# A change to a kernel

A Trainium2 kernel in raw Bass. Each change is traced through the code before it is run; then its result is given, and at the end why.

## The inputs

From the reference program:

~~~python
kernel_name = 'mk_decoder_postln_d1_seqx_r4_51a430'
~~~

The reference program's inputs, by name, type and shape:

~~~text
x: float32 [4, 1024, 256]
ctx_1024: float32 [4, 154, 256]
L0_attn_W_in: float32 [1024, 256]
L0_attn_conv_w: float32 [512, 1, 4]
L0_attn_conv_b: float32 [512]
L0_attn_W_x: float32 [33, 512]
L0_attn_A_log: float32 [512, 16]
L0_attn_D_param: float32 [512]
L0_attn_W_dt: float32 [512, 1]
L0_attn_b_dt: float32 [512]
L0_attn_W_out: float32 [256, 512]
L0_xattn_Wq: float32 [256, 16, 16]
L0_xattn_Wk: float32 [256, 16, 16]
L0_xattn_Wv: float32 [256, 16, 16]
L0_xattn_bq: float32 [16, 16]
L0_xattn_bk: float32 [16, 16]
L0_xattn_bv: float32 [16, 16]
L0_xattn_Wo: float32 [16, 16, 256]
L0_xattn_bo: float32 [256]
L0_ffn_gate_W: float32 [256, 4]
L0_ffn_gate_b: float32 [4]
L0_ffn_W1: float32 [4, 256, 256]
L0_ffn_b1: float32 [4, 256]
L0_ffn_g1: float32 [4, 256]
L0_ffn_be1: float32 [4, 256]
L0_ffn_W2: float32 [4, 256, 256]
L0_ffn_b2: float32 [4, 256]
L0_ffn_g2: float32 [4, 256]
L0_ffn_be2: float32 [4, 256]
~~~

## The kernel

This version passes the check below. Parts that the changes do not touch are left out, as marked.

~~~python
import concourse.bass as bass
from concourse import mybir
from contextlib import ExitStack
import numpy as np
F32 = mybir.dt.float32
BF16 = mybir.dt.bfloat16
ALU = mybir.AluOpType
ACT = mybir.ActivationFunctionType
AX = mybir.AxisListType
P = 128
BATCH, L, DM = 4, 1024, 256
DI, NS, TAPS = 512, 16, 4
CT = DI // P
KT = DM // P
HALF = 512
TT = L // P
TC = 256
HALO = TAPS - 1
CPB = L // TC
NCH = BATCH * CPB
CTT = TC // P
PARTS = 3
BC = 2 * NS
PROJ = PARTS * BC + 1
LN_EPS = 1e-5
PAR = {"A_log": (0, NS), "conv_w": (64, TAPS), "conv_b": (80, 1), "D": (84, 1), "W_dt": (88, 1), "b_dt": (92, 1)}
PAR_COLS = 96
NL = L // HALF
NH, HD, S = 16, 16, 154
BLK = 32
HG = P // BLK
G = NH // HG
SM = P
# ... lines 34 to 40 stand in the diff
        def sem(name):
# ... lines 42 to 48 stand in the diff
        negA = sb("negA", [P, CT * NS])
        diag_D = sb("diag_D", [P, CT, P])
        sel_bc_sb = sb("sel_bc_sb", [PARTS * BC, NS, P], BF16)
# ... lines 52 to 61 stand in the diff
        c_bc = sb("c_bc", [P, 2, NS, TC])
        decay = sb("decay", [P, RING, CT, TC])
        state = sb("state", [P, RING, CT, TC])
        state_c = sb("state_c", [P, RING, CT, TC])
        carry = sb("carry", [P, NS, CT])
# ... lines 67 to 73 stand in the diff
        var = sb("var", [P, CTT])
        lnv = sb("lnv", [P, CTT])
        rstd = sb("rstd", [P, CTT])
# ... lines 77 to 92 stand in the diff
        s_cb = [[sem(f"s_cb{q}{h}") for h in range(2)] for q in range(2)]
        s_x1 = [sem(f"s_x1{q}") for q in range(2)]
        s_cst = sem("s_cst")
# ... lines 96 to 104 stand in the diff
        s_projc = sem("s_projc")
        s_split = sem("s_split")
        s_step = sem("s_step")
        s_abs = sem("s_abs")
        s_sp = sem("s_sp")
        s_dt = sem("s_dt")
        s_u = sem("s_u")
# ... lines 112 to 115 left out
        s_carry = sem("s_carry")
# ... lines 117 to 122 stand in the diff
        s_mv = sem("s_mv")
# ... lines 124 to 126 left out
        def at(i, per, more=0):
            b, r = i
            return r * per + more if b is None else b * (CPB * per) + (r * per + more)
        def shift(i, n):
            return (i[0], i[1] + n)
        def is_first(i):
            return i[0] is None and i[1] == 0
# ... lines 134 to 137 left out
        def tokens(i, more=0, count=TC):
# ... lines 139 to 149 left out
        def _(sp):
# ... lines 151 to 158 left out
            def load_c(k):
# ... lines 160 to 164 left out
                sp.wait_ge(s_y, count)
                for h in range(2):
                    n = NS // 2
                    sp.dma_start(c_bc[:, q, h * n:(h + 1) * n, :],
                                 c_dram[bass.ds(at(k, NS, h * n), n), :].partition_broadcast(P)).then_inc(s_cb[q][h], 16)
# ... lines 170 to 176 stand in the diff
                if settle:
                    store_x1(shift(i, -2))
                    sp.wait_ge(s_x1[i[1] % 2], loads(shift(i, -2)))
                    load_res(i)
            def store_x1(k):
# ... lines 182 to 190 stand in the diff
            sp.dma_start(ident_sb[:, :], ident).then_inc(s_const, 16)
            sp.dma_start(w_out_sb[:, :, :], w_out.rearrange("(k p) n -> p k n", p=P)).then_inc(s_const, 16)
# ... lines 193 to 196 left out
            for dst, src in ahead:
                sp.dma_start(dst, src).then_inc(s_ahead, 16)
            turns(sp, turn)
            store_x1((None, NCH - 2))
            store_x1((None, NCH - 1))
            sp.wait_ge(s_x1[0], 16 * NCH // 2)
# ... lines 203 to 235 stand in the diff
                last.then_inc(s_proj, 1)
            def step_row(k):
# ... lines 238 to 252 stand in the diff
                nc.tensor.matmul(w_ps[:, 0:DM], ident_sb[:, :], res[:, k[1] % 2, t, :], start=False, stop=True)\
# ... lines 254 to 260 stand in the diff
            def add_state(i, n):
# ... lines 262 to 285 stand in the diff
                    elif prepare:
# ... lines 287 to 289 left out
                    elif finish:
                        add_state(last, NS + n - LAG)
                    for place, what in work:
# ... lines 293 to 339 stand in the diff
                nc.scalar.activation(parts[:, k[1] % 2, :], w_ps[0:PARTS * BC, 0:TC], ACT.Copy).then_inc(s_projc, 1)
            def terms(k, j):
                if j == 0:
                    act.wait_ge(s_step, at(k, 1, 1))
                nc.scalar.activation(dt_sb[:, k[1] % 2, j, :], w_ps[:, 0:TC], ACT.Abs,
                                     scale=col("W_dt", j), bias=col("b_dt", j)).then_inc(s_abs, 1)
                nc.scalar.activation(relu[:, j, :], w_ps[:, 0:TC], ACT.Relu,
                                     scale=col("W_dt", j), bias=col("b_dt", j)).then_inc(s_abs, 1)
            def softplus(k):
# ... lines 349 to 357 stand in the diff
            def normalise(k):
                act.wait_ge(s_nw, at(k, 7, 7))
                for t in range(CTT):
                    tile = res[:, k[1] % 2, t, :]
                    nc.scalar.activation(tile, tile, ACT.Identity, scale=rstd[:, t:t + 1],
                                         bias=shift_sb[:, t:t + 1]).then_inc(s_norm, 1)
            def guess(k):
                act.wait_ge(s_nw, at(k, 7, 1))
                nc.scalar.activation(lnv[:, :], var[:, :], ACT.Ln).then_inc(s_ln, 1)
                act.wait_ge(s_ln, at(k, 2, 1))
                nc.scalar.activation(rstd[:, :], lnv[:, :], ACT.Exp, scale=-0.5).then_inc(s_ln, 1)
            def step(i, n):
                for j in range(CT):
                    if j == 0:
                        if n == 0:
                            act.wait_ge(s_dt, at(i, 1, 1))
                        act.wait_ge(s_scan, at(i, NS * CT, n * CT + CT))
                        if n >= RING or not is_first(i):
                            nc.scalar.activation(carry[:, (n - RING) % NS, :], state[:, n % RING, :, TC - 1],
                                                 ACT.Copy).then_inc(s_carry, 1)
# ... lines 378 to 395 stand in the diff
                        if place == n:
# ... lines 397 to 422 stand in the diff
                q = k[1] % 2
                pool.wait_ge(s_sp, at(k, 2, 2))
                nc.gpsimd.tensor_tensor(dt_sb[:, q, :, :], dt_sb[:, q, :, :], relu[:, :, :], ALU.add).then_inc(s_dt, 1)
            def make_u(k):
# ... lines 427 to 436 stand in the diff
                nc.gpsimd.tensor_tensor(mean[:, :], stats[:, :, 1], stats[:, :, 4], ALU.add).then_inc(s_mv, 1)
                nc.gpsimd.tensor_tensor(newt[:, :], stats[:, :, 1], stats[:, :, 4], ALU.subtract).then_inc(s_mv, 1)
                nc.gpsimd.tensor_tensor(var[:, :], stats[:, :, 2], stats[:, :, 5], ALU.add).then_inc(s_mv, 1)
# ... lines 440 to 448 left out
            def newton(k):
# ... lines 450 to 456 left out
                nc.gpsimd.tensor_tensor(newt[:, :], one_half, newt[:, :], ALU.subtract).then_inc(s_nw, 1)
                pool.wait_ge(s_nw, at(k, 7, 5))
                nc.gpsimd.tensor_tensor(rstd[:, :], rstd[:, :], newt[:, :], ALU.mult).then_inc(s_nw, 1)
# ... lines 460 to 473 stand in the diff
                    pool.wait_ge(s_scan, at(i, NS * CT, (RING + n + 1) * CT))
                    pool.wait_ge(s_sum, at(i, NS, n + 1))
                    nc.gpsimd.tensor_tensor(state_c[:, n % RING, :, :], state[:, n % RING, :, :],
# ... lines 477 to 481 left out
            for c, value in enumerate((0.5, 1.5, 1.0 / DM, LN_EPS, -0.5)):
                nc.gpsimd.memset(coef[:, c, :], value).then_inc(s_coef, 1)
            half, one_half, per_dm, eps, minus_half = (coef[:, c, :] for c in range(5))
# ... lines 485 to 536 stand in the diff
                nc.vector.bn_stats(stats[:, t, :], res[:, q, t, :]).then_inc(s_st, 1)
# ... lines 538 to 561 left out
            def step(i, n, prepare, between):
# ... lines 563 to 568 left out
                elif prepare:
                    make_bu(shift(i, 1), 0, 0)
                between(4 * n + 2)
# ... lines 572 to 589 stand in the diff
                            what()
                for n in range(NS):
# ... lines 592 to 627 stand in the diff
        def sb(name, shape, dt=F32):
            return ctx.enter_context(nc.sbuf_tensor(name, shape, dt))
        def sem(name):
# ... lines 631 to 637 stand in the diff
        xa = sb("xa", [P, TT, DM])
        xt = sb("xt", [P, TT, DM])
        x1T = sb("x1T_sb", [P, KT, L])
        xT = sb("xT2_sb", [P, KT, L])
# ... lines 642 to 674 left out
        s_const = sem("a_const")
        s_prep = sem("a_prep")
        s_split = sem("a_split")
# ... lines 678 to 703 left out
        s_r = sem("a_r")
# ... lines 705 to 709 left out
        s_gate = sem("a_gate")
# ... lines 711 to 731 left out
# ... lines 732 to 738 stand in the diff
# ... lines 739 to 741 left out
        def _(sp):
            def load_x1(b, dst, ready):
                sp.dma_start(dst, x1[bass.ds(b * L, L), :].rearrange("(t p) n -> p t n", p=P)).then_inc(ready, 16)
            def load_ctx(b):
                sp.dma_start(ctx_sb[:, :, :], ctxT[:, bass.ds(b * S, S)].rearrange("(k p) n -> p k n", p=P)).then_inc(s_ctx, 16)
            load_ctx(0)
# ... lines 748 to 753 stand in the diff
                if more:
                    sp.wait_ge(s_xt, b * TRB + TRB)
                    load_x1(b + 1, stage, s_stage)
                    sp.wait_ge(s_kv, b * 3 + 3)
# ... lines 758 to 858 left out
                def project(t, groups):
                    for g in groups:
                        last = nc.tensor.matmul(ps[:, t % 4, 0:DM], oT[:, g, t * P:(t + 1) * P], wo_sb[:, g, :],
                                                start=g == 0, stop=g == G - 1)
                    if g == G - 1:
                        last.then_inc(s_proj, 1)
# ... lines 865 to 967 left out
            def guess(b, n):
                cols = TT if n in (0, NORMS - 1) else TG * E
                act.wait_ge(s_nw, b * NWB + 5 * n + 1)
                nc.scalar.activation(lnv[:, 0:cols], var[:, 0:cols], ACT.Ln).then_inc(s_ln, 1)
                act.wait_ge(s_ln, b * LNB + 2 * n + 1)
                nc.scalar.activation(rstd[:, 0:cols], lnv[:, 0:cols], ACT.Exp, scale=-0.5).then_inc(s_ln, 1)
# ... lines 974 to 1074 left out
        def _(dve):
# ... lines 1076 to 1091 left out
            def newton(b, n):
                cols, at = COUNTS[n], b * NWB + 5 * n
                v, r, w = var[:, 0:cols], rstd[:, 0:cols], newt[:, 0:cols]
                dve.wait_ge(s_ln, b * LNB + 2 * n + 2)
                nc.vector.tensor_tensor(w, r, r, ALU.mult).then_inc(s_nw, 1)
                dve.wait_ge(s_nw, at + 2)
                nc.vector.tensor_tensor(w, w, v, ALU.mult).then_inc(s_nw, 1)
                dve.wait_ge(s_nw, at + 3)
                nc.vector.tensor_scalar(w, w, -0.5, 1.5, ALU.mult, ALU.add).then_inc(s_nw, 1)
                dve.wait_ge(s_nw, at + 4)
                nc.vector.tensor_tensor(r, r, w, ALU.mult).then_inc(s_nw, 1)
                dve.wait_ge(s_nw, at + 5)
# ... lines 1104 to 1149 left out
            def normalise(n, scales, done):
                for i in range(TG):
                    for e in range(E):
                        c = i * E + e
                        tile = big[:, n, i, e * DM:(e + 1) * DM]
                        last = nc.vector.tensor_scalar(tile, tile, mean[:, c:c + 1], scales[:, c:c + 1],
                                                       ALU.subtract, ALU.mult)
                    last.then_inc(done, 1)
# ... lines 1158 to 1295 left out
            dve.wait_ge(s_split, 5)
            nc.vector.tensor_copy(brow[2 * BLK:3 * BLK, :], left[2 * BLK:3 * BLK, :]).then_inc(s_split, 1)
            dve.wait_ge(s_split, 6)
            maxima(0)
# ... lines 1300 to 1306 stand in the diff
    channels = lambda a: a.rearrange("(k p) n -> p k n", p=P)
    with ExitStack() as ctx:
        ident_sb = ctx.enter_context(nc.sbuf_tensor("ident_sb", [P, P], F32))
        s_ahead = ctx.enter_context(nc.semaphore("s_ahead"))
        w, ahead = {}, []
        for name, shape, source in (
                ("wq", [P, KT, G * P], channels(wq)), ("bqk", [P, 2 * G], bqk), ("wk", [P, KT, G * P], channels(wk)),
                ("wv", [P, KT, G * P], channels(wv)), ("bv", [P, G * P], bv.partition_broadcast(P)),
                ("swap", [P, P], swap), ("wo", [P, G, DM], channels(wo)), ("w1", [P, KT, E * DM], channels(w1)),
# ... lines 1316 to 1327 stand in the diff
    for q in range(PARTS):
        for n in range(NS):
            sel_bc[BC * q + n, n, :] = one
    sel_p = np.zeros((PROJ, P), np.float32)
    sel_p[PROJ - 1] = 1
    swap = np.zeros((P, P), np.float32)
# ... lines 1334 to 1337 left out
    ones3 = np.zeros((3 * BLK, P), np.uint16)
    ones3[0::BLK] = one
    before = np.tri(E, k=-1, dtype=np.float32).reshape(E * E)
    return dict(ident=np.eye(P, dtype=np.float32), sel_bc=sel_bc, sel_p=sel_p, swap=swap, ones3=ones3, before=before)
def _layout(inputs):
    f32 = np.float32
    attn = lambda n: np.asarray(inputs["L0_attn_" + n])
    xatt = lambda n: np.asarray(inputs["L0_xattn_" + n])
    ffn = lambda n: np.asarray(inputs["L0_ffn_" + n])
    per_channel = lambda a: a.reshape(CT, P, -1).transpose(1, 0, 2).reshape(P, -1)
    def heads(w, spare=0):
# ... lines 1349 to 1352 left out
        return o.reshape(w.shape[:-2] + (NH * BLK,))
    x = np.asarray(inputs["x"]).reshape(BATCH * L, DM)
    par = np.zeros((P, PAR_COLS), f32)
    par[:, 0:PAR_COLS] = np.concatenate([per_channel(attn(n)) for n in
                                         ("A_log", "conv_w", "conv_b", "D_param", "W_dt", "b_dt")], 1)
    w_x = attn("W_x").T
    wo = np.zeros((NH, BLK, DM), f32)
    wo[:, :HD] = xatt("Wo")
    wo[0, HD] = xatt("bo")
# ... lines 1362 to 1368 stand in the diff
        bqk=np.concatenate([heads(xatt("bq")).reshape(G, P).T, heads(xatt("bk"), 1).reshape(G, P).T], 1),
        bv=heads(xatt("bv"), HD),
        w1=ffn("W1").transpose(1, 0, 2).reshape(DM, E * DM), w2=ffn("W2").reshape(E * DM, DM),
# ... lines 1372 to 1378 stand in the diff
    from concourse.bass_utils import run_bass_kernel_spmd
# ... lines 1380 to 1382 left out
    for name in _ARGS:
        a = np.ascontiguousarray(data[name])
        arrays["in_" + name] = a
        args.append(nc.dram_tensor("in_" + name, a.shape, mybir.dt.from_np(a.dtype), kind="ExternalInput").ap())
# ... lines 1387 to 1390 left out
~~~

## The check

Each version is built for the chip and then run in the instruction-level simulator with its race detector on. The run must end, and the outputs must be finite and agree with the reference within bounds. A version can fail by a data race, a semaphore race, a deadlock, NaN or inf, wrong values, a read of memory that it has not written, or a refusal by the build. The simulator fills memory that was never written with NaN and refuses most reads of bytes that still belong to an earlier tile.

## Change 1, to the kernel above

~~~diff
--- before.py
+++ after.py
@@ -34,7 +34,7 @@
 SR = S - SM
 E = 4
 TG = 4
-def mamba_block(nc, x, xT, w_in, w_x, w_out, par, ident_sb, ident, sel_bc, sel_p, c_dram, x1, ahead, s_ahead):
+def mamba_block(nc, x, xT, w_in, cw, w_x, w_out, par, ident_sb, ident, sel_bc, sel_p, c_dram, x1, ahead, s_ahead):
     with ExitStack() as ctx:
         def sb(name, shape, dt=F32):
             return ctx.enter_context(nc.sbuf_tensor(name, shape, dt))
@@ -42,7 +42,8 @@
             return ctx.enter_context(nc.semaphore(name))
         RING = 4
         LAG = 2
-        w_in_sb = sb("w_in_sb", [P, KT, 2 * DI])
+        w_conv = sb("w_conv", [P, TAPS, KT, DI])
+        w_gate = sb("w_gate", [P, KT, DI])
         w_x_sb = sb("w_x_sb", [P, CT, PROJ])
         w_out_sb = sb("w_out_sb", [P, CT, DM])
         par_sb = sb("par_sb", [P, PAR_COLS])
@@ -52,10 +53,7 @@
         sel_p_sb = sb("sel_p_sb", [PROJ, P])
         xT_sb = sb("xT_sb", [P, 2, KT, HALO + TC])
         xs = sb("xs", [P, 2, CT, TC])
-        x_raw = sb("x_raw", [P, CT, HALO + TC])
-        tnh = sb("tnh", [P, CT, TC])
-        tnh_z = sb("tnh_z", [P, CT, TC])
-        gate = sb("gate", [P, 2, CT, TC])
+        gate = sb("gate", [P, 2, CTT, DI])
         relu = sb("relu", [P, CT, TC])
         dt_sb = sb("dt_sb", [P, 2, CT, TC])
         u_sb = sb("u_sb", [P, 2, CT, TC])
@@ -67,7 +65,9 @@
         rest = sb("rest", [PARTS * BC, TC])
         proj = sb("proj", [PROJ, 2, TC])
         parts = sb("parts", [PARTS * BC, 2, TC], BF16)
-        y_sb = sb("y_sb", [P, CT, TC])
+        yg = sb("yg", [P, CTT, DI])
+        y_sb = sb("y_sb", [P, CTT, DI])
+        zc = y_sb
         res = sb("res", [P, 2, CTT, DM])
         stats = sb("stats", [P, CTT, 6])
         mean = sb("mean", [P, CTT])
@@ -77,16 +77,20 @@
         newt = sb("newt", [P, CTT])
         shift_sb = sb("shift_sb", [P, CTT])
         coef = sb("coef", [P, 5, CTT])
+        w_conv_raw = state_c[:, 0, :, :].rearrange("p a b -> p (a b)").rearrange("p (k n) -> p k n", k=KT)
+        cw_sb = state_c[:, 1:3, :, :].rearrange("p r a b -> p (r a b)").rearrange("p (t n) -> p t n", t=TAPS)
         def bank(name, n=1):
             return ctx.enter_context(nc.psum_tensor(name, [P, n * HALF], F32))
         b_ps = [bank("b_ps0"), bank("b_ps1")]
         bu_ps = [bank(f"bu_ps{k}") for k in range(3)]
-        y_ps = bank("y_ps", 2)
+        y_ps = bank("y_ps", CTT)
         w_ps = bank("w_ps")
         def col(name, j, k=0):
             first, per = PAR[name]
             return par_sb[:, first + j * per + k:first + j * per + k + 1]
         s_in_w = sem("s_in_w")
+        s_gate_w = sem("s_gate_w")
+        s_wc = sem("s_wc")
         s_const = sem("s_const")
         s_xT = [sem(f"s_xT{q}") for q in range(2)]
         s_res = [sem(f"s_res{q}") for q in range(2)]
@@ -96,9 +100,8 @@
         s_par = sem("s_par")
         s_coef = sem("s_coef")
         s_in = sem("s_in")
-        s_conv0 = sem("s_conv0")
-        s_conv = sem("s_conv")
-        s_tanh = sem("s_tanh")
+        s_xc = sem("s_xc")
+        s_zc = sem("s_zc")
         s_silu = sem("s_silu")
         s_gate = sem("s_gate")
         s_proj = sem("s_proj")
@@ -117,6 +120,8 @@
         s_sc = sem("s_sc")
         s_sum = sem("s_sum")
         s_y = sem("s_y")
+        s_yb = sem("s_yb")
+        s_yc = sem("s_yc")
         s_out = sem("s_out")
         s_r = sem("s_r")
         s_st = sem("s_st")
@@ -170,7 +175,7 @@
             def turn(i, prepare, finish, settle):
                 k = shift(i, 1)
                 if i[0] is not None or i[1] + 2 < NCH:
-                    sp.wait_ge(s_in, at(i, 6, 6))
+                    sp.wait_ge(s_in, at(i, 4, 4))
                     load_xT(shift(i, 2))
                 if prepare:
                     load_c(k)
@@ -182,9 +187,12 @@
                 q = k[1] % 2
                 sp.wait_ge(s_norm, at(k, CTT, 2 * CTT))
                 sp.dma_start(x1[tokens(k), :].rearrange("(t p) n -> p t n", p=P), res[:, q, :, :]).then_inc(s_x1[q], 16)
-            sp.dma_start(w_in_sb[:, :, :], w_in.rearrange("(k p) n -> p k n", p=P)).then_inc(s_in_w, 16)
+            w_halves = w_in.rearrange("(k p) (h n) -> p k h n", p=P, h=2)
+            sp.dma_start(w_conv_raw[:, :, :], w_halves[:, :, 0, :]).then_inc(s_in_w, 16)
+            sp.dma_start(cw_sb[:, :, :], cw.partition_broadcast(P)).then_inc(s_in_w, 16)
             load_xT((None, 0))
             sp.dma_start(par_sb[:, :], par).then_inc(s_in_w, 16)
+            sp.dma_start(w_gate[:, :, :], w_halves[:, :, 1, :]).then_inc(s_gate_w, 16)
             sp.dma_start(w_x_sb[:, :, :], w_x.rearrange("(k p) n -> p k n", p=P)).then_inc(s_const, 16)
             sp.dma_start(sel_p_sb[:, :], sel_p).then_inc(s_const, 16)
             sp.dma_start(sel_bc_sb[:, :, :], sel_bc.bitcast(BF16)).then_inc(s_const, 16)
@@ -203,33 +211,38 @@
             sp.wait_ge(s_x1[1], 16 * NCH // 2)
         @block.tensor
         def _(pe):
-            def x_tile(k, j):
-                q, skip = k[1] % 2, HALO if k[1] % CPB == 0 else 0
+            def conv(k, j):
+                q, first = k[1] % 2, k[1] % CPB == 0
                 if j == 0:
                     pe.wait_ge(s_xT[q], loads(k))
                     if not is_first(k):
                         pe.wait_ge(s_abs, at(k, 2 * CT, 0))
                         pe.wait_ge(s_r, at(k, CTT, 0))
+                elif j == 2:
+                    pe.wait_ge(s_xc, at(k, CT, 2))
+                at_col = (j % 2) * TC
+                for back in range(TAPS):
+                    skip = back if first else 0
+                    for c in range(KT):
+                        last = nc.tensor.matmul(w_ps[:, at_col + skip:at_col + TC],
+                                                w_conv[:, TAPS - 1 - back, c, j * P:(j + 1) * P],
+                                                xT_sb[:, q, c, HALO + skip - back:HALO + TC - back],
+                                                start=back == 0 and c == 0, stop=back == TAPS - 1 and c == KT - 1,
+                                                skip_group_check=True)
+                if j % 2:
+                    last.then_inc(s_in, 1)
+            def z_tile(k, t):
+                if t == 0:
+                    pe.wait_ge(s_xc, at(k, CT, CT))
                 else:
-                    pe.wait_ge(s_conv0, at(k, 2 * CT, 2 * j))
+                    pe.wait_ge(s_zc, at(k, CTT, t))
                 for c in range(KT):
-                    last = nc.tensor.matmul(w_ps[:, skip:HALO + TC], w_in_sb[:, c, j * P:(j + 1) * P],
-                                            xT_sb[:, q, c, skip:HALO + TC], start=c == 0, stop=c == KT - 1)
-                last.then_inc(s_in, 1)
-            def z_pair(k, h):
-                if h == 0:
-                    pe.wait_ge(s_conv0, at(k, 2 * CT, 2 * CT))
-                else:
-                    pe.wait_ge(s_gate, at(k, 2, 1))
-                for e in range(2):
-                    m = CT + 2 * h + e
-                    for c in range(KT):
-                        last = nc.tensor.matmul(w_ps[:, e * TC:(e + 1) * TC], w_in_sb[:, c, m * P:(m + 1) * P],
-                                                xT_sb[:, k[1] % 2, c, HALO:HALO + TC], start=c == 0, stop=c == KT - 1)
+                    last = nc.tensor.matmul(w_ps[:, :], xT_sb[:, k[1] % 2, c, HALO + t * P:HALO + (t + 1) * P],
+                                            w_gate[:, c, :], start=c == 0, stop=c == KT - 1)
                 last.then_inc(s_in, 1)
             def project(k):
                 pe.wait_ge(s_silu, at(k, 1, 1))
-                pe.wait_ge(s_gate, at(k, 2, 2))
+                pe.wait_ge(s_zc, at(k, CTT, CTT))
                 for j in range(CT):
                     last = nc.tensor.matmul(w_ps[0:PROJ, 0:TC], w_x_sb[:, j, :], xs[:, k[1] % 2, j, :],
                                             start=j == 0, stop=j == CT - 1)
@@ -238,15 +251,25 @@
                 pe.wait_ge(s_projc, at(k, 2, 2))
                 nc.tensor.matmul(w_ps[:, 0:TC], sel_p_sb[:, :], proj[:, k[1] % 2, :], start=True, stop=True)\
                   .then_inc(s_step, 1)
-            def out_tile(k, t):
+            def y_back(k, t):
                 if t == 0:
                     more = k[0] is not None or k[1] + 2 < NCH
                     pe.wait_ge(s_y, at(k, 16, 48))
                     pe.wait_ge(s_abs, at(k, 2 * CT, 6 * CT) if more else 2 * CT * NCH)
+                    if not more:
+                        pe.wait_ge(s_r, at(k, CTT, 2 * CTT))
                 else:
-                    pe.wait_ge(s_r, at(k, CTT, 2 * CTT + 1))
+                    pe.wait_ge(s_yc, at(k, CTT, t))
                 for j in range(CT):
-                    nc.tensor.matmul(w_ps[:, 0:DM], y_sb[:, j, t * P:(t + 1) * P], w_out_sb[:, j, :],
+                    last = nc.tensor.transpose(w_ps[:, j * P:(j + 1) * P], yg[:, t, j * P:(j + 1) * P], ident_sb[:, :])
+                last.then_inc(s_yb, 1)
+            def out_tile(k, t):
+                if t == 0:
+                    pe.wait_ge(s_yc, at(k, CTT, CTT))
+                else:
+                    pe.wait_ge(s_r, at(k, CTT, 2 * CTT + t))
+                for j in range(CT):
+                    nc.tensor.matmul(w_ps[:, 0:DM], y_sb[:, t, j * P:(j + 1) * P], w_out_sb[:, j, :],
                                      start=j == 0, stop=False)
                 if t == 0:
                     pe.wait_ge(s_res[k[1] % 2], loads(k))
@@ -254,7 +277,7 @@
                   .then_inc(s_out, 1)
             def b_row(i, n):
                 if n == 0:
-                    pe.wait_ge(s_split, at(i, 5, 5))
+                    pe.wait_ge(s_split, at(i, 4, 4))
                 pe.wait_ge(s_bu, at(i, 2 * NS, 2 * n + 2))
                 nc.tensor.matmul(b_ps[n % 2][:, 0:TC], sel_bc_sb[:, n, :], parts[:, i[1] % 2, :], start=True, stop=True)\
                   .then_inc(s_b, 1)
@@ -262,24 +285,29 @@
                 if n == 0:
                     pe.wait_ge(s_y, at(i, 16, 32))
                 if n == 1:
+                    for t in range(CTT):
+                        for j in range(CT):
+                            nc.tensor.matmul(y_ps[:, t * DI + j * P:t * DI + (j + 1) * P],
+                                             xs[:, i[1] % 2, j, t * P:(t + 1) * P], diag_D[:, j, :],
+                                             start=False, stop=False, skip_group_check=True)
+                pe.wait_ge(s_sc, at(i, NS, RING + n + 1))
+                for t in range(CTT):
                     for j in range(CT):
-                        nc.tensor.matmul(y_ps[:, j * TC:(j + 1) * TC], diag_D[:, j, :], xs[:, i[1] % 2, j, :],
-                                         start=False, stop=False, skip_group_check=True)
-                pe.wait_ge(s_sc, at(i, NS, RING + n + 1))
-                for h in range(2):
-                    last = nc.tensor.matmul(y_ps[:, h * HALF:(h + 1) * HALF], ident_sb[:, :],
-                                            state_c[:, n % RING, 2 * h:2 * h + 2, :],
-                                            start=n == 0, stop=n == NS - 1)
+                        last = nc.tensor.matmul(y_ps[:, t * DI + j * P:t * DI + (j + 1) * P],
+                                                state_c[:, n % RING, j, t * P:(t + 1) * P], ident_sb[:, :],
+                                                start=n == 0 and j == 0, stop=n == NS - 1, is_transpose=True,
+                                                skip_group_check=True)
                 last.then_inc(s_sum, 1)
             def turn(i, prepare, finish, settle):
                 k, last = shift(i, 1), shift(i, -1)
                 work = []
                 if prepare:
-                    work += [(0, lambda: x_tile(k, 0)), (1, lambda: x_tile(k, 1)), (2, lambda: x_tile(k, 2)),
-                             (3, lambda: x_tile(k, 3)), (4, lambda: z_pair(k, 0)), (6, lambda: z_pair(k, 1)),
-                             (8, lambda: project(k)), (8, lambda: step_row(k))]
+                    work += [(0, lambda: conv(k, 0)), (1, lambda: conv(k, 1)), (3, lambda: conv(k, 2)),
+                             (4, lambda: conv(k, 3)), (5, lambda: z_tile(k, 0)), (6, lambda: z_tile(k, 1)),
+                             (8, lambda: project(k)), (9, lambda: step_row(k))]
                 if finish:
-                    work += [(11, lambda: out_tile(last, 0)), (12, lambda: out_tile(last, 1))]
+                    work += [(11, lambda: y_back(last, 0)), (12, lambda: y_back(last, 1)),
+                             (13, lambda: out_tile(last, 0)), (14, lambda: out_tile(last, 1))]
                 for n in range(NS):
                     if n + 2 < NS:
                         b_row(i, n + 2)
@@ -293,47 +321,49 @@
                         if place == n:
                             what()
             pe.sem_inc(s_r, 2 * CTT)
-            pe.wait_ge(s_in_w, 2 * 16)
+            pe.wait_ge(s_wc, TAPS)
             first = (None, 0)
             for j in range(CT):
-                x_tile(first, j)
-            z_pair(first, 0)
-            z_pair(first, 1)
+                conv(first, j)
+            pe.wait_ge(s_gate_w, 16)
+            for t in range(CTT):
+                z_tile(first, t)
             pe.wait_ge(s_const, 5 * 16)
             project(first)
             step_row(first)
             b_row(first, 0)
             b_row(first, 1)
-            pe.wait_ge(s_par, 3 + CT)
+            pe.wait_ge(s_par, 2 + CT)
             turns(pe, turn)
+            last = (None, NCH - 1)
             for n in range(NS - LAG, NS):
-                add_state((None, NCH - 1), n)
-            out_tile((None, NCH - 1), 0)
-            out_tile((None, NCH - 1), 1)
+                add_state(last, n)
+            for t in range(CTT):
+                y_back(last, t)
+            for t in range(CTT):
+                out_tile(last, t)
         @block.scalar
         def _(act):
-            def first_tap(k, j):
-                act.wait_ge(s_in, at(k, 6, j + 1))
-                if j == 0 and (k[0] is not None or k[1] >= 2):
+            def take_conv(k, h):
+                act.wait_ge(s_in, at(k, 4, h + 1))
+                if h == 0 and (k[0] is not None or k[1] >= 2):
                     act.wait_ge(s_sum, at(k, NS, RING + 2 - 2 * NS))
-                if not is_first(k):
-                    act.wait_ge(s_conv, at(k, 3 * CT, 3 * (j + 1 - CT)))
-                skip = HALO if k[1] % CPB == 0 else 0
-                nc.scalar.activation(x_raw[:, j, skip:], w_ps[:, skip:HALO + TC], ACT.Copy).then_inc(s_conv0, 1)
-                nc.scalar.activation(xs[:, k[1] % 2, j, :], w_ps[:, HALO:HALO + TC], ACT.Identity,
-                                     scale=col("conv_w", j, TAPS - 1), bias=col("conv_b", j)).then_inc(s_conv0, 1)
-            def tanh_x(k):
-                act.wait_ge(s_conv, at(k, 3 * CT, 3 * CT))
-                if not is_first(k):
-                    act.wait_ge(s_silu, at(k, 1, 0))
-                nc.scalar.activation(tnh[:, :, :], xs[:, k[1] % 2, :, :], ACT.Tanh).then_inc(s_tanh, 1)
-                act.wait_ge(s_tanh, at(k, 4, 2))
-                nc.scalar.activation(tnh[:, :, :], tnh[:, :, :], ACT.Copy, bias=1.0).then_inc(s_tanh, 1)
-            def tanh_z(k, h):
-                if h == 0:
-                    nc.scalar.preload_act_table_set("exp_and_others")
-                act.wait_ge(s_in, at(k, 6, CT + h + 1))
-                nc.scalar.activation(tnh_z[:, 2 * h:2 * h + 2, :], w_ps[:, :], ACT.Tanh, scale=0.5).then_inc(s_tanh, 1)
+                for e in range(2):
+                    j = 2 * h + e
+                    nc.scalar.activation(xs[:, k[1] % 2, j, :], w_ps[:, e * TC:(e + 1) * TC], ACT.Identity,
+                                         bias=col("conv_b", j)).then_inc(s_xc, 1)
+            def take_z(k, t):
+                act.wait_ge(s_in, at(k, 4, 2 + t + 1))
+                nc.scalar.activation(zc[:, t, :], w_ps[:, :], ACT.Copy).then_inc(s_zc, 1)
+            def silus(k):
+                q = k[1] % 2
+                nc.scalar.preload_act_table_set("silu_and_others")
+                act.wait_ge(s_xc, at(k, CT, CT))
+                nc.scalar.activation(xs[:, q, :, :], xs[:, q, :, :], ACT.Silu).then_inc(s_silu, 1)
+                act.wait_ge(s_zc, at(k, CTT, CTT))
+                act.wait_ge(s_y, at(k, 16, 16))
+                nc.scalar.activation(gate[:, q, :, :], zc[:, :, :], ACT.Silu).then_inc(s_gate, 1)
+                nc.scalar.preload_act_table_set("natural_log_exp_and_others")
             def copies(k):
                 act.wait_ge(s_proj, at(k, 1, 1))
                 nc.scalar.activation(proj[:, k[1] % 2, :], w_ps[0:PROJ, 0:TC], ACT.Copy).then_inc(s_projc, 1)
@@ -349,9 +379,11 @@
                 d = dt_sb[:, k[1] % 2, :, :]
                 act.wait_ge(s_abs, at(k, 2 * CT, 2 * CT))
                 nc.scalar.activation(d, d, ACT.Exp, scale=-1.0).then_inc(s_sp, 1)
-                nc.scalar.preload_act_table_set("natural_log_exp_and_others")
                 act.wait_ge(s_sp, at(k, 2, 1))
                 nc.scalar.activation(d, d, ACT.Ln, bias=1.0).then_inc(s_sp, 1)
+            def take_y_back(k, t):
+                act.wait_ge(s_yb, at(k, CTT, t + 1))
+                nc.scalar.activation(y_sb[:, t, :], w_ps[:, :], ACT.Copy).then_inc(s_yc, 1)
             def take_sum(k, t):
                 act.wait_ge(s_out, at(k, CTT, t + 1))
                 nc.scalar.activation(res[:, k[1] % 2, t, :], w_ps[:, 0:DM], ACT.Copy).then_inc(s_r, 1)
@@ -378,18 +410,18 @@
                     nc.scalar.activation(decay[:, n % RING, j, :], dt_sb[:, i[1] % 2, j, :], ACT.Exp,
                                          scale=negA[:, j * NS + n:j * NS + n + 1]).then_inc(s_decay, 1)
             def turn(i, prepare, finish, settle):
-                k = shift(i, 1)
+                k, last, old = shift(i, 1), shift(i, -1), shift(i, -2)
                 work = []
+                if settle:
+                    work += [(0, lambda: take_sum(old, 0)), (1, lambda: take_sum(old, 1)), (5, lambda: guess(old)),
+                             (9, lambda: normalise(old))]
                 if prepare:
-                    work += [(3, lambda: first_tap(k, 0)), (4, lambda: first_tap(k, 1)), (5, lambda: first_tap(k, 2)),
-                             (6, lambda: first_tap(k, 3)), (7, lambda: tanh_z(k, 0)), (7, lambda: tanh_x(k)),
-                             (9, lambda: tanh_z(k, 1)), (12, lambda: copies(k)), (12, lambda: terms(k, 0)),
-                             (12, lambda: terms(k, 1)), (12, lambda: terms(k, 2)), (12, lambda: terms(k, 3)),
-                             (12, lambda: softplus(k))]
-                if settle:
-                    work += [(2, lambda: guess(shift(i, -2))), (8, lambda: normalise(shift(i, -2)))]
+                    work += [(4, lambda: take_conv(k, 0)), (7, lambda: take_conv(k, 1)), (8, lambda: take_z(k, 0)),
+                             (9, lambda: take_z(k, 1)), (10, lambda: silus(k)), (11, lambda: copies(k)),
+                             (12, lambda: terms(k, 0)), (12, lambda: terms(k, 1)), (12, lambda: terms(k, 2)),
+                             (12, lambda: terms(k, 3)), (13, lambda: softplus(k))]
                 if finish:
-                    work += [(14, lambda: take_sum(shift(i, -1), 0)), (15, lambda: take_sum(shift(i, -1), 1))]
+                    work += [(14, lambda: take_y_back(last, 0)), (15, lambda: take_y_back(last, 1))]
                 for n in range(NS):
                     step(i, n)
                     for place, what in work:
@@ -397,26 +429,30 @@
                             what()
             act.sem_inc(s_scan, RING * CT)
             act.sem_inc(s_y, 32)
-            act.wait_ge(s_in_w, 2 * 16)
+            act.wait_ge(s_in_w, 3 * 16)
             nc.scalar.activation(negA[:, :], par_sb[:, 0:CT * NS], ACT.Exp).then_inc(s_par, 1)
-            act.wait_ge(s_par, 3)
-            first = (None, 0)
-            for j in range(CT):
-                first_tap(first, j)
-            tanh_z(first, 0)
-            tanh_x(first)
-            tanh_z(first, 1)
+            first, last = (None, 0), (None, NCH - 1)
+            take_conv(first, 0)
+            take_conv(first, 1)
+            for t in range(CTT):
+                take_z(first, t)
+            silus(first)
             copies(first)
             for j in range(CT):
                 terms(first, j)
             softplus(first)
+            act.wait_ge(s_par, 2)
             turns(act, turn)
-            guess((None, NCH - 2))
-            normalise((None, NCH - 2))
             for t in range(CTT):
-                take_sum((None, NCH - 1), t)
-            guess((None, NCH - 1))
-            normalise((None, NCH - 1))
+                take_sum(shift(last, -1), t)
+            guess(shift(last, -1))
+            normalise(shift(last, -1))
+            for t in range(CTT):
+                take_y_back(last, t)
+            for t in range(CTT):
+                take_sum(last, t)
+            guess(last)
+            normalise(last)
         @block.gpsimd
         def _(pool):
             def make_dt(k):
@@ -427,10 +463,18 @@
                 q = k[1] % 2
                 pool.wait_ge(s_dt, at(k, 1, 1))
                 nc.gpsimd.tensor_tensor(u_sb[:, q, :, :], dt_sb[:, q, :, :], xs[:, q, :, :], ALU.mult).then_inc(s_u, 1)
-            def silu_x(k):
-                pool.wait_ge(s_tanh, at(k, 4, 3))
-                nc.gpsimd.tensor_tensor(xs[:, k[1] % 2, :, :], xs[:, k[1] % 2, :, :], tnh[:, :, :], ALU.mult)\
-                  .then_inc(s_silu, 1)
+            def split(k):
+                q = k[1] % 2
+                mid, low = slice(BC, 2 * BC), slice(2 * BC, 3 * BC)
+                pool.wait_ge(s_projc, at(k, 2, 2))
+                nc.gpsimd.tensor_tensor(rest[low, :], proj[low, q, :], parts[low, q, :], ALU.subtract).then_inc(s_split, 1)
+                nc.gpsimd.tensor_tensor(parts[mid, q, :], proj[mid, q, :], parts[mid, q, :], ALU.subtract)\
+                  .then_inc(s_split, 1)
+                pool.wait_ge(s_split, at(k, 4, 1))
+                nc.gpsimd.tensor_tensor(parts[low, q, :], proj[low, q, :], parts[low, q, :], ALU.subtract)\
+                  .then_inc(s_split, 1)
+                pool.wait_ge(s_split, at(k, 4, 3))
+                nc.gpsimd.tensor_tensor(parts[low, q, :], rest[low, :], parts[low, q, :], ALU.subtract).then_inc(s_split, 1)
             def variance(k):
                 pool.wait_ge(s_norm, at(k, CTT, CTT))
                 pool.wait_ge(s_st, at(k, CTT, CTT))
@@ -460,14 +504,12 @@
                 pool.wait_ge(s_nw, at(k, 7, 6))
                 nc.gpsimd.tensor_tensor(shift_sb[:, :], mean[:, :], rstd[:, :], ALU.mult).then_inc(s_nw, 1)
             def turn(i, prepare, finish, settle):
-                k, last, q = shift(i, 1), shift(i, -1), i[1] % 2
+                k, old, q = shift(i, 1), shift(i, -2), i[1] % 2
                 work = []
+                if settle:
+                    work += [(2, lambda: variance(old)), (4, lambda: newton(old))]
                 if prepare:
-                    work += [(6, lambda: silu_x(k)), (11, lambda: make_dt(k)), (12, lambda: make_u(k))]
-                if settle:
-                    work.append((2, lambda: newton(shift(i, -2))))
-                if finish:
-                    work.append((14, lambda: variance(last)))
+                    work += [(9, lambda: split(k)), (11, lambda: make_dt(k)), (12, lambda: make_u(k))]
                 for n in range(NS):
                     if n % (NS // 2) == 0:
                         pool.wait_ge(s_cb[q][n // (NS // 2)], loads(i))
@@ -485,52 +527,24 @@
             pool.sem_inc(s_sum, RING)
             pool.sem_inc(s_norm, CTT)
             pool.wait_ge(s_coef, 5)
+            first, last = (None, 0), (None, NCH - 1)
+            split(first)
+            make_dt(first)
+            make_u(first)
             turns(pool, turn)
-            newton((None, NCH - 2))
-            variance((None, NCH - 1))
-            newton((None, NCH - 1))
+            for k in (shift(last, -1), last):
+                variance(k)
+                newton(k)
         @block.vector
         def _(dve):
-            def tap(k, j, back):
-                if back == 1:
-                    dve.wait_ge(s_conv0, at(k, 2 * CT, 2 * j + 2))
-                else:
-                    dve.wait_ge(s_conv, at(k, 3 * CT, 3 * j + back - 1))
-                skip = back if k[1] % CPB == 0 else 0
-                out = xs[:, k[1] % 2, j, skip:TC]
-                nc.vector.scalar_tensor_tensor(out=out, in0=x_raw[:, j, HALO + skip - back:HALO + TC - back],
-                                               scalar=col("conv_w", j, TAPS - 1 - back), in1=out,
-                                               op0=ALU.mult, op1=ALU.add).then_inc(s_conv, 1)
-            def gate_z(k, h):
-                if h == 0 and (k[0] is not None or k[1] >= 2):
-                    dve.wait_ge(s_y, at(k, 16, 16))
-                dve.wait_ge(s_tanh, at(k, 4, 3 * h + 1))
-                nc.vector.scalar_tensor_tensor(out=gate[:, k[1] % 2, 2 * h:2 * h + 2, :].rearrange("p j n -> p (j n)"),
-                                               in0=tnh_z[:, 2 * h:2 * h + 2, :].rearrange("p j n -> p (j n)"), scalar=1.0,
-                                               in1=w_ps[:, :], op0=ALU.add, op1=ALU.mult).then_inc(s_gate, 1)
-            def split(k, step):
-                q = k[1] % 2
-                mid, low = slice(BC, 2 * BC), slice(2 * BC, 3 * BC)
-                if step == 0:
-                    dve.wait_ge(s_projc, at(k, 2, 2))
-                    nc.vector.tensor_tensor(rest[:, :], proj[0:PARTS * BC, q, :], parts[:, q, :], ALU.subtract)\
-                      .then_inc(s_split, 1)
-                elif step == 1:
-                    dve.wait_ge(s_split, at(k, 5, 1))
-                    nc.vector.tensor_copy(parts[mid, q, :], rest[mid, :]).then_inc(s_split, 1)
-                    nc.vector.tensor_copy(parts[low, q, :], rest[low, :]).then_inc(s_split, 1)
-                elif step == 2:
-                    dve.wait_ge(s_split, at(k, 5, 3))
-                    nc.vector.tensor_tensor(rest[low, :], rest[low, :], parts[low, q, :], ALU.subtract).then_inc(s_split, 1)
-                else:
-                    dve.wait_ge(s_split, at(k, 5, 4))
-                    nc.vector.tensor_copy(parts[low, q, :], rest[low, :]).then_inc(s_split, 1)
             def take_y(k):
                 q = k[1] % 2
                 dve.wait_ge(s_sum, at(k, NS, RING + NS))
-                nc.vector.scalar_tensor_tensor(out=y_sb[:, :, :].rearrange("p j n -> p (j n)"), in0=y_ps[:, :], scalar=0.5,
-                                               in1=gate[:, q, :, :].rearrange("p j n -> p (j n)"),
-                                               op0=ALU.mult, op1=ALU.mult).then_inc(s_y, 16)
+                dve.wait_ge(s_gate, at(k, 1, 1))
+                if not is_first(k):
+                    dve.wait_ge(s_yb, at(k, CTT, 0))
+                nc.vector.tensor_tensor(yg[:, :, :], y_ps[:, :].rearrange("p (t n) -> p t n", t=CTT), gate[:, q, :, :],
+                                        ALU.mult).then_inc(s_y, 16)
             def moments(k, t):
                 q = k[1] % 2
                 dve.wait_ge(s_r, at(k, CTT, 2 * CTT + t + 1))
@@ -572,18 +586,12 @@
                 scans(i, n, 1)
                 between(4 * n + 3)
             def turn(i, prepare, finish, settle):
-                k, last = shift(i, 1), shift(i, -1)
+                last, old = shift(i, -1), shift(i, -2)
                 work = []
-                if prepare:
-                    for j in range(CT):
-                        for back in (1, 2, 3):
-                            work.append((4 * j + 7 + back, lambda j=j, back=back: tap(k, j, back)))
-                    work += [(4 * 7, lambda: gate_z(k, 0)), (4 * 8 + 3, lambda: gate_z(k, 1))]
-                    for m in range(4):
-                        work.append((4 * 10 + 1 + m, lambda m=m: split(k, m)))
                 if finish:
-                    work += [(4 * 2 + 1, lambda: take_y(last)),
-                             (4 * 13 + 2, lambda: moments(last, 0)), (4 * 14 + 3, lambda: moments(last, 1))]
+                    work += [(4 * 2 + 1, lambda: take_y(last))]
+                if settle:
+                    work += [(4 * 0 + 3, lambda: moments(old, 0)), (4 * 1 + 3, lambda: moments(old, 1))]
                 def between(place):
                     for p, what in work:
                         if p == place:
@@ -592,36 +600,24 @@
                     step(i, n, prepare, between)
             dve.sem_inc(s_bu, 4)
             dve.sem_inc(s_sc, RING)
+            dve.wait_ge(s_in_w, 2 * 16)
+            for tap in range(TAPS - 1, -1, -1):
+                nc.vector.tensor_tensor(w_conv[:, tap, :, :], w_conv_raw[:, :, :],
+                                        cw_sb[:, tap, :].unsqueeze(1).to_broadcast([P, KT, DI]), ALU.mult).then_inc(s_wc, 1)
             dve.wait_ge(s_par, 1)
             nc.vector.tensor_scalar(negA[:, :], negA[:, :], -1.0, None, ALU.mult).then_inc(s_par, 1)
-            first_col, end_col = PAR["conv_w"][0], PAR["D"][0]
-            nc.vector.tensor_scalar(par_sb[:, first_col:end_col], par_sb[:, first_col:end_col], 0.5, None,
-                                    ALU.mult).then_inc(s_par, 1)
-            dve.wait_ge(s_par, 3)
-            first = (None, 0)
-            for j in range(CT):
-                for back in (1, 2, 3):
-                    tap(first, j, back)
-            gate_z(first, 0)
-            dve.wait_ge(s_tanh, 3)
-            nc.vector.tensor_tensor(xs[:, 0, :, :], xs[:, 0, :, :], tnh[:, :, :], ALU.mult).then_inc(s_silu, 1)
-            gate_z(first, 1)
-            for m in range(4):
-                split(first, m)
             dve.wait_ge(s_const, 5 * 16)
             for j in range(CT):
                 nc.vector.tensor_scalar(diag_D[:, j, :], ident_sb[:, :], col("D", j), None, ALU.mult).then_inc(s_par, 1)
-            dve.wait_ge(s_sp, 2)
-            nc.vector.tensor_tensor(dt_sb[:, 0, :, :], dt_sb[:, 0, :, :], relu[:, :, :], ALU.add).then_inc(s_dt, 1)
-            dve.wait_ge(s_dt, 1)
-            nc.vector.tensor_tensor(u_sb[:, 0, :, :], dt_sb[:, 0, :, :], xs[:, 0, :, :], ALU.mult).then_inc(s_u, 1)
+            first, last = (None, 0), (None, NCH - 1)
             make_bu(first, 0, 0)
             turns(dve, turn)
-            last = (None, NCH - 1)
+            for t in range(CTT):
+                moments(shift(last, -1), t)
             take_y(last)
             for t in range(CTT):
                 moments(last, t)
-def attn_ffn_block(nc, x1, ctxT, ident_sb, w, ahead, s_ahead, be2, bias_rows, before, out):
+def attn_ffn_block(nc, x1, ctxT, ident_sb, w, ahead, s_ahead, g2, be2, bias_rows, before, out):
     U = G * NL
     NT = TT // TG
     with ExitStack() as ctx:
@@ -631,7 +627,8 @@
             return ctx.enter_context(nc.semaphore(name))
         wq_sb, wk_sb, wv_sb, wo_sb, w1_sb, w2_sb = (w[n] for n in ("wq", "wk", "wv", "wo", "w1", "w2"))
         bqk_sb, bv_sb, swap_sb, gw_sb, gb_sb = (w[n] for n in ("bqk", "bv", "swap", "gw", "gb"))
-        lnp_sb, g2_sb, ones3_sb = (w[n] for n in ("lnp", "g2", "ones3"))
+        lnp_sb, ones3_sb = (w[n] for n in ("lnp", "ones3"))
+        g2_sb = sb("g2_sb", [P, E * DM])
         be2_sb = sb("be2_sb", [P, E * DM])
         before_sb = sb("before_sb", [P, E * E])
         brow = sb("brow", [3 * BLK, 2 * E * DM], BF16)
@@ -732,7 +729,7 @@
         NMB = 6 * NORMS
         KVB, GDB, ACB = 1 + 3 * HG, 12, TT * (E + 1)
         block = ctx.enter_context(nc.Block())
-        LOADS = 2
+        LOADS = 3
         SHARED = 1
         def turns(eng, turn):
             with eng.Fori(0, BATCH - 1) as b:
@@ -748,6 +745,7 @@
             load_x1(0, stage, s_stage)
             sp.dma_start(big[0:3 * BLK, 1, 0:2, :], bias_rows.rearrange("q (a n) -> q a n", a=2)).then_inc(s_brow, 16)
             load_x1(0, xa[:, :, :], s_x)
+            sp.dma_start(g2_sb[:, :], g2.partition_broadcast(P)).then_inc(s_const, 16)
             sp.dma_start(be2_sb[:, :], be2.partition_broadcast(P)).then_inc(s_const, 16)
             sp.dma_start(before_sb[:, :], before.partition_broadcast(P)).then_inc(s_const, 16)
             def turn(b, more):
@@ -1300,7 +1298,7 @@
             subtract_maxima(0)
             dve.wait_ge(s_const, LOADS * 16)
             turns(dve, turn)
-def decoder_block(nc, x, xT, w_in, w_x, w_out, par, ident, sel_bc, sel_p, ctxT, wq, wk, wv, wo, bqk, bv, swap,
+def decoder_block(nc, x, xT, w_in, cw, w_x, w_out, par, ident, sel_bc, sel_p, ctxT, wq, wk, wv, wo, bqk, bv, swap,
                   w1, w2, gw, gb, lnp, bias_rows, ones3, g2, be2, before, out):
     c_dram = nc.dram_tensor("c_scratch", (NCH * NS, TC), F32).ap()
     x1 = nc.dram_tensor("x1_scratch", (BATCH * L, DM), F32).ap()
@@ -1316,12 +1314,11 @@
                 ("w2", [P, E * KT, DM], channels(w2)), ("gw", [P, KT, E], channels(gw)),
                 ("gb", [P, E], gb.partition_broadcast(P)),
                 ("lnp", [P, 2 * E * KT], lnp),
-                ("g2", [P, E * DM], g2.partition_broadcast(P)),
                 ("ones3", [3 * BLK, P], ones3.bitcast(BF16))):
             w[name] = ctx.enter_context(nc.sbuf_tensor(name + "_sb", shape, BF16 if name == "ones3" else F32))
             ahead.append((w[name][tuple(slice(None) for _ in shape)], source))
-        mamba_block(nc, x, xT, w_in, w_x, w_out, par, ident_sb, ident, sel_bc, sel_p, c_dram, x1, ahead, s_ahead)
-        attn_ffn_block(nc, x1, ctxT, ident_sb, w, ahead, s_ahead, be2, bias_rows, before, out)
+        mamba_block(nc, x, xT, w_in, cw, w_x, w_out, par, ident_sb, ident, sel_bc, sel_p, c_dram, x1, ahead, s_ahead)
+        attn_ffn_block(nc, x1, ctxT, ident_sb, w, ahead, s_ahead, g2, be2, bias_rows, before, out)
 def _constants():
     one = 0x3F80
     sel_bc = np.zeros((PARTS * BC, NS, P), np.uint16)
@@ -1362,7 +1359,7 @@
     bias_rows = np.zeros((3 * BLK, 2 * E * DM), f32)
     bias_rows[0::BLK] = np.concatenate([ffn("b1").reshape(-1), ffn("b2").reshape(-1)])
     return dict(
-        x=x, xT=x.T, w_in=attn("W_in").T,
+        x=x, xT=x.T, w_in=attn("W_in").T, cw=attn("conv_w")[:, 0, :].T,
         w_x=np.concatenate([w_x[:, :BC]] * PARTS + [w_x[:, BC:]], 1), w_out=attn("W_out").T, par=par,
         ctxT=np.asarray(inputs["ctx_1024"]).reshape(BATCH * S, DM).T,
         wq=heads(xatt("Wq")), wk=heads(xatt("Wk")), wv=heads(xatt("Wv")), wo=wo.reshape(NH * BLK, DM),
@@ -1372,7 +1369,7 @@
         gw=ffn("gate_W"), gb=ffn("gate_b"),
         lnp=np.concatenate([ffn("g1").reshape(E * KT, P).T, ffn("be1").reshape(E * KT, P).T], 1),
         bias_rows=bias_rows, g2=ffn("g2").reshape(-1), be2=ffn("be2").reshape(-1), **_constants())
-_ARGS = ["x", "xT", "w_in", "w_x", "w_out", "par", "ident", "sel_bc", "sel_p", "ctxT", "wq", "wk", "wv", "wo",
+_ARGS = ["x", "xT", "w_in", "cw", "w_x", "w_out", "par", "ident", "sel_bc", "sel_p", "ctxT", "wq", "wk", "wv", "wo",
          "bqk", "bv", "swap", "w1", "w2", "gw", "gb", "lnp", "bias_rows", "ones3", "g2", "be2", "before"]
 def kernel(**inputs):
     import concourse.bacc as bacc
~~~

### Trace

1. Hunks in order.
- Signatures gain `cw`; `w_in_sb` becomes `w_conv` and `w_gate`.
- `x_raw`, `tnh`, `tnh_z` go; `gate` and `y_sb` become token-shaped; `yg` arrives; `zc = y_sb`.
- `w_conv_raw` and `cw_sb` are views of `state_c` slots 0 and 1:3. `y_ps` stays two banks.
- Semaphores: `s_gate_w`, `s_wc`, `s_xc`, `s_zc`, `s_yb`, `s_yc` are new; `s_conv0`, `s_conv`, `s_tanh` go; `s_in` is 4 per chunk, `s_split` 4, `s_gate` 1.
- SP: three DMAs on `s_in_w`, one on `s_gate_w`.
- PE: `conv`, `z_tile`, `y_back`, `out_tile`, transposing `add_state`.
- ACT: `take_conv`, `take_z`, `silus`, `take_y_back`, new places.
- Pool: `split`, first-chunk `make_dt`/`make_u`, moved `variance`.
- DVE: weight build, `take_y` by `tensor_tensor`, moved `moments`.
- Second block: `g2_sb` becomes local, `LOADS = 3`. Host: `cw` argument.

2. Space. Per partition, `w_conv` 16384 plus `w_gate` 4096 plus `yg` 4096 are added. `w_in_sb` 8192, `x_raw` 4144, `tnh` and `tnh_z` 8192 and the shared `g2` 4096 go. That is 24576 against 24624, so the first block does not grow. PSUM is 2+3+2+1 = 8 banks.

3. Views. `state_c[:, 0]` has 4·256 = 1024 elements = KT·512; slots 1:3 have 2048 = TAPS·512. Pool first writes slot 0 after `pool.wait_ge(s_scan, ...(RING + n + 1) * CT)`, which needs real DVE scans, later on DVE than the weight build. No overlap with the staging data.

4. Who writes the staging bytes before DVE reads them? SP issues
`sp.dma_start(w_conv_raw...).then_inc(s_in_w, 16)`, `sp.dma_start(cw_sb...).then_inc(s_in_w, 16)`, `load_xT((None, 0))`, then `sp.dma_start(par_sb[:, :], par).then_inc(s_in_w, 16)`. The total is 48. DVE does `dve.wait_ge(s_in_w, 2 * 16)` and at once reads `w_conv_raw` and `cw_sb`. Does 32 mean the first two DMAs landed? The third increments the same semaphore, and no wait on the first two is printed before it is issued. `load_xT`'s body is left out, but the calls shown put its waits outside it, and its own load does not signal these two. The Trainium skill's DMA page says that completion is not FIFO per issuing engine and that DMAs in flight sharing one semaphore can fill each other's count. Thus `par` at 16 plus `w_conv_raw` at 16 gives 32 with `cw_sb` still landing. `par_sb` is only 96 columns, against 2048 for `cw_sb`. The later `dve.wait_ge(s_par, 1)`, which follows ACT's wait for 48, stands after the multiplies. The suspicion stays open: 32 can be met by different increments.

5. By contrast ACT waits `s_in_w` for `3 * 16`, the whole count. `s_gate_w` has a single DMA, and `s_const` has five DMAs against `5 * 16`. These are exact.

6. `conv` in PSUM. j=0 takes columns 0:256, j=1 256:512. `start` only at back 0, c 0, where skip is 0, so every column is overwritten first. The j=1 start clears the bank's bits but j=0 is complete and its data stays. For the first chunk, back 3 writes 3:256 from xT 3:256, 253 columns each. Correct.

7. `add_state`: `start=n == 0 and j == 0` clears a bank per t; j=1..3 then find clear bits and overwrite. Later rows add as fp32 `is_transpose`. Does a transpose accumulate? The Trainium skill's PSUM page denies it for 1- and 2-byte elements only and says an fp32 transpose sets the bits; it does not state fp32 accumulation outright. A residual risk, not a finding. The D term at n=1 has the same [token, channel] layout: lhsT `xs` tokens, rhs `diag_D`.

8. Counts. `s_in`: conv j=1, j=3, two z tiles = 4; SP waits `at(i, 4, 4)`. `s_split`: four Pool increments, PE waits 4. `s_par`: ACT 1, DVE 1, then CT, PE waits `2 + CT`. All agree.

9. `split` arithmetic. low: rest = proj − hi; parts[low] becomes bf16(proj − hi) after `s_split` ≥ 1; after 3, rest − that. mid = proj − hi. The same three parts as before. Operands are SBUF only, starting at 32 and 64, so Pool may take them.

10. `zc` against `y_sb`. In turn i, `take_z` (8, 9), `silus` reads (10), then `take_y_back` writes (14). Between them ACT waits on its own later `s_abs` and `s_sp`, so the read is past. The next `take_z` waits `s_in` from a z tile that PE issues after `out_tile`; matmuls complete in order by the skill. `gate[q]` reuse: `at(k, 16, 16)` = 16k+16 = 32 + 16(k−1), `take_y(k−2)` done. Closed.

11. Deadlock. PE place 12 (`y_back` 1) waits for ACT place 14; ACT step 14 needs scans through row 10. PE has issued `b_row` to 14 and `add_state` to 10, so DVE and Pool can advance. PE place 14 (`out_tile` 1) waits for `take_sum` at ACT place 0 of the next turn; that step needs scans through row 12, with `b_row` 15 and `add_state` 12 already out. PE place 8 needs ACT 10 (scan 6); Pool place 9 needs ACT 11 (scan 7). Pool place 4 needs ACT 5. No cycle on the printed lines.

12. `w_ps` hand-over. `conv(k, 0)` waits `s_r` ≥ 2k, with 4 preset: `take_sum(k−3)` done. `y_back` waits `s_abs` 8k+24, the terms of k+2. In the last turn `s_r` ≥ 2k+4 covers `take_sum(k−1)`. For the last chunk that pairs with ACT's `take_sum(shift(last, -1), t)`. Closed.

13. `take_y` has one PSUM input and one SBUF input; legal. `yg` reuse waits `s_yb` at 2k, `y_back(k−1)`. `g2_sb` now arrives under `s_const`, with LOADS 3 for three DMAs; its readers are left out, so that stays unjudged. Whether the table name `silu_and_others` is accepted: the Trainium skill does not say.

14. Weighing. The riskiest new access is DVE's read of `cw_sb` behind `s_in_w` ≥ 32 of 48. Step 4 found nothing that closes it, and it comes at the very start, before any chunk. The unordered read follows from the same miscounted wait, so the ambiguous wait ranks first, above the transpose question. The remaining doubt is whether DMAs of one queue are taken as ordered by the checker. The forecast is a semaphore race.

Verdict before the run: it fails with a semaphore race (chance of passing: 24 in 100).

### Result

The version failed with a semaphore race.

~~~text
SemaphoreRace: DVE (I-5257) waits for semaphore $101 s_in_w >= 32, which can be met by SP (I-52) (incremented it to 16), SP (I-53) (incremented it to 32) and also by SP (I-53) (incremented it to 32), SP (I-55) (incremented it to 48): on hardware the wait may pass after either.
~~~

## Trying a fix

Step 4 already found it: DVE (I-5257) waits `s_in_w >= 32`, while SP I-52, I-53 and I-55 together raise it to 48, so 32 need not include `cw_sb`. The repair must make DVE wait for the whole count, as ACT does.

~~~diff
--- before.py
+++ after.py
@@ -601,5 +601,5 @@
             dve.sem_inc(s_bu, 4)
             dve.sem_inc(s_sc, RING)
-            dve.wait_ge(s_in_w, 2 * 16)
+            dve.wait_ge(s_in_w, 3 * 16)
             for tap in range(TAPS - 1, -1, -1):
                 nc.vector.tensor_tensor(w_conv[:, tap, :, :], w_conv_raw[:, :, :],
~~~

At 48 all three increments are needed, so both staging tiles have landed before the multiplies. SP issues all three loads without a printed wait on DVE, so no cycle arises. In the first block the printed waits on `s_const` and `s_gate_w` match their totals: five and one. What remains is what the early stop hid: fp32 transposes accumulating in `y_ps`, the moved moments and the new reuse waits, whose left-out parts cannot be checked. Chance of passing: 68 in 100.

The patched version failed with a data race.

~~~text
RaceCondition: Serialization hazard (Pool instruction with Q7 core 0 reading SBUF partitions 64-79 then Pool instruction with Q7 core 4 reading SBUF partitions 64-79): the earlier instruction is Pool instruction #14 and engine Pool is only synchronized with Pool instructions through #13 when the current instruction issues; two Q7 cores both reading, or both writing, the same 16 SBUF partitions at the same time can corrupt data and hang the Pool engine (seen on trn2 hardware). Make the Pool engine wait for the earlier instruction's completion before it issues the current one.
Earlier instruction:
I-4181 :  PL TensorTensor wait:S[s_split]>=3 out=[dt.bfloat16@parts_set+32768:[[512, 32], [1, 256]]] in=[dt.float32@rest_set+16384:[[256, 32], [1, 256]], dt.bfloat16@parts_set+32768:[[512, 32], [1, 256]]] op=AluOpType.subtract  update:S[s_split]++1
Current instruction:
[cut]
~~~

### A second try, on top of the first

The first fault is gone; another that it hid now shows. Pool I-4181, #14, waits `s_split >= 3` and is the last subtract of `split(first)`. It starts at partition 64, so core 0 serves 64-79. The current instruction is cut; next printed is the add of `make_dt(first)`, starting at 0, where core 4 serves 64-79 and only `s_sp` is awaited. Pool needs a wait for `s_split` 4 after that subtract. The entry has the same slip: in a turn, full-width Pool work, likely the `state_c` multiply, precedes `rest[low, :]` with no printed completion wait. The first subtract can start at partition 0, keeping each core on its own rows; waiting for it before `mid` and `low` then covers the earlier Pool work without assuming a left-out `s_sc` count.

~~~diff
--- before.py
+++ after.py
@@ -468,12 +468,14 @@
                 mid, low = slice(BC, 2 * BC), slice(2 * BC, 3 * BC)
                 pool.wait_ge(s_projc, at(k, 2, 2))
-                nc.gpsimd.tensor_tensor(rest[low, :], proj[low, q, :], parts[low, q, :], ALU.subtract).then_inc(s_split, 1)
+                nc.gpsimd.tensor_tensor(rest[:, :], proj[0:PARTS * BC, q, :], parts[:, q, :], ALU.subtract)\
+                  .then_inc(s_split, 1)
+                pool.wait_ge(s_split, at(k, 4, 1))
                 nc.gpsimd.tensor_tensor(parts[mid, q, :], proj[mid, q, :], parts[mid, q, :], ALU.subtract)\
                   .then_inc(s_split, 1)
-                pool.wait_ge(s_split, at(k, 4, 1))
                 nc.gpsimd.tensor_tensor(parts[low, q, :], proj[low, q, :], parts[low, q, :], ALU.subtract)\
                   .then_inc(s_split, 1)
                 pool.wait_ge(s_split, at(k, 4, 3))
                 nc.gpsimd.tensor_tensor(parts[low, q, :], rest[low, :], parts[low, q, :], ALU.subtract).then_inc(s_split, 1)
+                pool.wait_ge(s_split, at(k, 4, 4))
             def variance(k):
                 pool.wait_ge(s_norm, at(k, CTT, CTT))
~~~

Both changes of start partition now stand behind a Pool wait, and `mid` and `low` rows do not overlap. `s_split` still gains four per chunk, and the new waits need only Pool's own earlier increments, so they add no cycle. Rows 0-63 of `rest` have no other printed reader. The values stay as before. The risk is a third fault, in the turns or in the fp32 transposes accumulating in `y_ps`. Chance of passing: 74 in 100.

The patched version passed the check.

The pass confirms both repairs together; the patched version was not run on a chip. It cures both faults. The weight build now also waits for `par_sb`, which it does not read; a separate semaphore would avoid that. `mid` loses its overlap with the first subtract, which now covers 96 rows. The entry hazard in turns rests partly on left-out lines, and no run tested that hunk alone. For "Both changes of start partition": `mid` to `low` is a third, unwaited, on disjoint rows.

## Why change 1 failed

A partial count on a semaphore shared by loads in flight together does not name its loads: the Trainium skill's DMA page says that completion is not FIFO per issuing engine, and that loads in flight together can fill each other's count. Before the change 32 was exact, since the printed lines put just `w_in_sb` and `par_sb` on `s_in_w`. By that page a chip could be harmed too: DVE could build `w_conv` from stale bytes.

The second fault has its own rule. In a Pool compute instruction the Q7 cores are counted from the operand's start partition, so a changed start gives the same rows to another core. The message's current instruction is cut, so that it is the add of `make_dt(first)` is read from the program order. Before the change the printed `split` ran on DVE, so these narrow subtracts were not Pool work. The hazard of two cores on the same 16 partitions is real on trn2. Not run on a chip.

The trace in hindsight. The forecast was right, and for the real cause. Step 4 decided it: 48 available, 32 awaited, with `par` able to fill the count. It worked the case where `cw_sb` is late; the message names the case where the first load is late, the same fault.

The sums recounted in step 2 hold, 24576 against 24624 bytes. Step 9 has the arithmetic right, but its "so Pool may take them" looked at memory and start partitions alone and missed that starts at 32 and 64 shift the rows among the Q7 cores. That was the fault hidden behind the first.

Step 4 allowed for the left-out body of `load_xT`; step 13 left the `g2_sb` readers unjudged. The first result settles step 14's doubt for this wait: the increments of these loads of one queue are not taken as ordered. The patched version keeps the fp32 transposes of step 7 and the `silu_and_others` name of step 13, and its pass settles both doubts as far as the check goes.

To carry over. When a load is added to a semaphore that other loads already share, recount the total and check that every wait on it asks for the full count, or that each load the wait does not count is issued only after that wait or after the counted loads have landed, or has its own semaphore; issue order on the queue does not say which loads a partial count covers. When work moves to Pool, compare start partitions with its Pool neighbours, and keep the same start or put a completion wait or an explicit drain wherever a different start has two cores both reading, or both writing, the same 16 partitions.
